# A change to a kernel

A Trainium2 kernel in raw Bass. Each change is traced through the code before it is run; then its result is given, and at the end why.

## The inputs

From the reference program:

~~~python
kernel_name = 'mk_gnn_resnorm_d4_gnn_r32_0ad430'
~~~

The reference program's inputs, by name, type and shape:

~~~text
x: float32 [3125, 128]
src: int32 [53125]
dst: int32 [53125]
edge_attr_20: float32 [53125, 20]
edge_attr_64: float32 [53125, 64]
edge_weight: float32 [53125]
L0_gnn_eps: float32 [4]
L0_gnn_W1: float32 [4, 32, 128]
L0_gnn_b1: float32 [4, 32]
L0_gnn_g1: float32 [4, 32]
L0_gnn_bt1: float32 [4, 32]
L0_gnn_W2: float32 [4, 32, 32]
L0_gnn_b2: float32 [4, 32]
L0_gnn_g2: float32 [4, 32]
L0_gnn_bt2: float32 [4, 32]
L0_gnn_W3: float32 [4, 128, 32]
L0_gnn_b3: float32 [4, 128]
L1_gnn_W1: float32 [128, 320]
L1_gnn_b1: float32 [128]
L1_gnn_W2: float32 [128, 128]
L1_gnn_b2: float32 [128]
L1_gnn_U1: float32 [128, 256]
L1_gnn_c1: float32 [128]
L1_gnn_U2: float32 [128, 128]
L1_gnn_c2: float32 [128]
L2_gnn_W1: float32 [3, 128, 256]
L2_gnn_W2: float32 [3, 256, 128]
L2_gnn_gamma: float32 [3, 256]
L2_gnn_beta: float32 [3, 256]
L2_gnn_t: float32 [3]
L3_gnn_W_in: float32 [128, 128]
L3_gnn_b_in: float32 [128]
L3_gnn_W_f: float32 [128, 20]
L3_gnn_b_f: float32 [128]
L3_gnn_W_out: float32 [128, 128]
L3_gnn_b_out: float32 [128]
~~~

## The kernel

This version passes the check below. Parts that the changes do not touch are left out, as marked.

~~~python
import numpy as np
import concourse.bass as bass
import concourse.mybir as mybir
from contextlib import ExitStack
F32, BF16, F16 = mybir.dt.float32, mybir.dt.bfloat16, mybir.dt.float16
I32, I16 = mybir.dt.int32, mybir.dt.int16
ALU = mybir.AluOpType
ACT = mybir.ActivationFunctionType
AX = mybir.AxisListType
N = 3125
E = 53125
D = 128
P = 125
NT = N // P
NC = E // P
CR = 85
CJ = NC // CR
WN = 20
NW = (N + WN - 1) // WN
# ... lines 20 to 24 left out
NKEY = NW
# ... lines 26 to 29 left out
NP = len(PIECES)
ACT_P = [0, 2, 4]
DVE_P = [1, 3, 5, 6]
GL, GH = 4, 32
FE, FR = 64, 20
ROW = 24
ONE_C, RCUT_C, DST_C, SRC_C = 20, 21, 22, 23
AL, AH = 3, 256
# ... lines 38 to 43 left out
SPLIT = 2048.0
# ... lines 45 to 48 left out
GIN_TURNS = 14
EARLY_BINS, FIRST_TILE = 4, 3
LOG2 = float(np.log(2.0))
EW, PAIR = 128, 2
PAIRS = -(-E // (PAIR * EW))
TP = PAIRS // 2
# ... lines 55 to 61 stand in the diff
class Steps:
    def __init__(self, eng, sem, base=0, apart=False):
        self.eng, self.sem, self.base, self.n, self.apart = eng, sem, base, 0, apart
    def __call__(self, ins):
        self.n += 1
        ins.then_inc(self.sem, 1)
        self.eng.wait_ge(self.sem, self.base + self.n)
        if self.apart:
            self.eng.nop(nofuse=True)
class Words:
    def __init__(self, region, at=0, end=None):
        self.region, self.at, self.end = region, at, end or region.shape[1]
    def __call__(self, rows, cols, dt=F32):
        words = cols if dt in (F32, I32) else (cols + 1) // 2
        ap = self.region[:, self.at:self.at + words]
        self.at += words
        assert self.at <= self.end, (self.at, self.end)
        return (ap if dt == F32 else ap.bitcast(dt))[0:rows, 0:cols]
def build(nc, a, out):
    ctx = ExitStack()
    with ctx, nc.allow_non_contiguous_dma(reason="small columns"):
        used, held = {}, []
        def sem(name):
            used[name] = used.get(name, 0) + 1
            held.append(nc.alloc_semaphore(f"{name}_{used[name]}"))
            return held[-1]
# ... lines 88 to 92 left out
        adj_all = ctx.enter_context(nc.sbuf_tensor("adj", [128, NT * N + WN - 5], F16))
        adj = adj_all[0:P, 0:NT * N].rearrange("p (s n) -> p s n", n=N)
        work = ctx.enter_context(nc.sbuf_tensor("work", [128, 4 * N], F32))
        extra = ctx.enter_context(nc.sbuf_tensor("extra", [128, 2048], F32))
        small = ctx.enter_context(nc.sbuf_tensor("small", [128, 1256], F32))
        ranges = ctx.enter_context(nc.sbuf_tensor("ranges", [1, RW], I32))
        ident = ctx.enter_context(nc.sbuf_tensor("ident", [128, 128], F32))
        pay = ctx.enter_context(nc.sbuf_tensor("pay", [P, 2 * SC * ROW], F32))
        ps = ctx.enter_context(nc.psum_tensor("ps", [128, 8, 512], F32))
        T = [work[:, k * N:(k + 1) * N] for k in range(4)]
        p_rows = nc.dram_tensor("p_rows", (N, D), F32, kind="Internal").ap()
# ... lines 104 to 107 left out
        over_d = nc.dram_tensor("over_d", (NC,), I32, kind="Internal").ap()
        x_kept = nc.dram_tensor("x_kept", (D, N), F32, kind="Internal").ap()
        G = dict(nc=nc, a=a, out=out, sem=sem, adj=adj, adj_all=adj_all[0:P, :], over_d=over_d, adj_words=adj_all[:, :].bitcast(F32), work=work, small=small, extra=extra,
# ... lines 111 to 120 left out
        first = mlp_first(G)
        phase(layernorm, early=first)
# ... lines 123 to 131 left out
def prepare(G, keep, ranks):
    nc, a, sem, work, ranges, ident, ps = (G[k] for k in ("nc", "a", "sem", "work", "ranges", "ident", "ps"))
    key_v, low_v, key_c, low_c, over_n = (keep[k] for k in ("key_v", "low_v", "key_c", "low_c", "over_n"))
    hi, before, rest = (ranks[k] for k in ("bins", "before", "upto"))
    over_d = G["over_d"]
    ROWS = CJ * P
    o_ = Words(work, 0, KEPT)
    dst_i, src_i = o_(CR, ROWS, I32), o_(CR, ROWS, I32)
# ... lines 140 to 143 left out
    keys, keym, start, extra = w_(CR, 2 * NKEY), w_(CR, 2 * NKEY), w_(CR, NW), w_(CR, NW)
    SLOTS = CJ + F - 1
# ... lines 146 to 152 left out
    s_rows, s_load, s_const, s_v = sem("rows_loaded"), sem("sources_loaded"), sem("constants_ready"), sem("vector_step")
# ... lines 154 to 157 left out
    HALF = F * NW // 2
    with nc.Block() as block:
        @block.sync
        def _(eng):
            eng.dma_start(dst_i, a["dst"].rearrange("(r c) -> r c", r=CR)).then_inc(s_rows, 16)
            eng.dma_start(src_i, a["src"].rearrange("(r c) -> r c", r=CR)).then_inc(s_rows, 16)
# ... lines 164 to 168 left out
        def _(eng):
            imprecise = dict(allow_small_or_imprecise_dtypes=True)
            step = Steps(eng, s_p)
            for out, size in ((lo, 0), (up, 1)):
                eng.iota(out, pattern=[[WN, NW]], base=WN * size, channel_multiplier=0,
                         **imprecise).then_inc(s_const, 1)
            eng.iota(chunk_id, pattern=[[1, CJ]], base=1, channel_multiplier=CJ, **imprecise).then_inc(s_const, 1)
            eng.iota(base_w, pattern=[[WBASE, NW]], base=0, channel_multiplier=0, **imprecise).then_inc(s_const, 1)
            eng.iota(win_id, pattern=[[1, NW + 1]], base=0, channel_multiplier=0, **imprecise).then_inc(s_const, 1)
            eng.memset(ident[:, :], 0.0)
            eng.memset(rest, 1.0).then_inc(s_const, 1)
            step(eng.memset(before, 1.0))
            eng.affine_select(out=ident[:, :], in_=ident[:, :], compare_op=ALU.not_equal, fill=1.0, base=0,
                              pattern=[[-1, 128]], channel_multiplier=1).then_inc(s_const, 1)
            eng.affine_select(out=before, in_=before, compare_op=ALU.is_gt, fill=0.0, base=0,
                              pattern=[[1, P]], channel_multiplier=-1)
            eng.affine_select(out=rest, in_=rest, compare_op=ALU.is_ge, fill=0.0, base=0,
                              pattern=[[-1, P]], channel_multiplier=1).then_inc(s_const, 1)
# ... lines 187 to 191 left out
        def _(eng):
            for b, h in MOVES:
                eng.wait_ge(s_moved, h + 1)
                eng.activation(low_v[:, h * HALF:(h + 1) * HALF], ps[0:P, b + 2, 0:HALF], ACT.Copy).then_inc(s_out, 1)
            eng.activation(low_c[:, 0:NC].rearrange("p (r j) -> p r j", j=CJ),
                           ps[0:P, 1, 0:NC].rearrange("p (j r) -> p r j", j=CJ), ACT.Copy).then_inc(s_out, 1)
        @block.tensor
        def _(eng):
            eng.wait_ge(s_const, 8)
# ... lines 201 to 217 left out
        def _(eng):
# ... lines 219 to 228 left out
            eng.wait_ge(s_const, 8)
# ... lines 230 to 285 left out
def adjacency(G, keep):
    nc, sem, work, ps, adj_all, adj, over_d = (
        G[k] for k in ("nc", "sem", "work", "ps", "adj_all", "adj", "over_d"))
# ... lines 289 to 308 left out
    s_const, s_code, s_used, s_kept = sem("constants_ready"), sem("hots_ready"), sem("hots_used"), sem("window_kept")
    s_over, s_x, s_sum, s_added = sem("list_loaded"), sem("listed_hot"), sem("listed_summed"), sem("listed_added")
    s_low = sem("remainders_turned")
    GV = WG * F
    def groups(eng, body):
# ... lines 314 to 320 left out
    with nc.Block() as block:
# ... lines 322 to 325 left out
        def _(eng):
            imprecise = dict(allow_small_or_imprecise_dtypes=True)
            eng.iota(code, pattern=[[1, WCOLS]], base=0, channel_multiplier=0, **imprecise).then_inc(s_const, 1)
            eng.iota(base_w, pattern=[[WBASE, NW]], base=0, channel_multiplier=0, **imprecise).then_inc(s_const, 1)
            eng.iota(code16, pattern=[[1, WCOLS]], base=0, channel_multiplier=0, **imprecise).then_inc(s_neg, 1)
            eng.memset(one, 1.0).then_inc(s_neg, 1)
            eng.memset(adj_all[:, NT * N:NT * N + WN - 5], 0.0).then_inc(s_const, 1)
            eng.iota(low_iota, pattern=[[1, P], [0, F]], base=0, channel_multiplier=0, **imprecise).then_inc(s_const, 1)
        @block.vector
        def _(eng):
# ... lines 336 to 338 left out
            eng.wait_ge(s_const, 4)
# ... lines 340 to 354 left out
            eng.wait_ge(s_kept, NW + 2 * WG)
            eng.wait_ge(s_over, 16)
            count = listed(eng)
            with eng.Fori(0, count) as i:
# ... lines 359 to 361 left out
                eng.tensor_scalar(code_x, code, base_w[:, bass.ds(w, 1)], key_c[:, bass.ds(c, 1)],
                                  ALU.add, ALU.is_equal).then_inc(s_x, 1)
# ... lines 364 to 367 left out
                last = adj_all[:, bass.ds(w * WN + (NT * N - N), WN)]
                eng.tensor_tensor(at, at, total[:, 0:NT - 1, :], ALU.add)
                eng.tensor_tensor(last, last, total[:, NT - 1, :], ALU.add).then_inc(s_added, 1)
# ... lines 371 to 373 left out
        def _(eng):
            for _ in range(2 * WG):
                eng.nop(nofuse=True).then_inc(s_kept, 1)
            def near(g, k):
# ... lines 378 to 381 left out
                eng.activation(ring[k][F - 1], far[i], ACT.Relu, scale=-1.0, bias=one).then_inc(s_near, 1)
# ... lines 383 to 385 left out
            def body(g, parity, n):
                for k in range(n):
# ... lines 388 to 393 left out
                    eng.activation(out, ps[0:P, parity * WG + k, 0:WCOLS].rearrange("p (s c) -> p s c", c=WN)[:, :, 0:cols],
                                   ACT.Copy).then_inc(s_kept, 1)
            groups(eng, body)
        @block.tensor
        def _(eng):
            for _ in range(GV):
                eng.nop(nofuse=True).then_inc(s_used, 1)
            def body(g, parity, n):
                for k in range(n):
                    eng.wait_ge(s_kept, g * WG + k + 1)
# ... lines 404 to 417 left out
def gin(G, ranks):
    nc, a, sem, small, ident, ps, adj, T = (G[k] for k in ("nc", "a", "sem", "small", "ident", "ps", "adj", "T"))
# ... lines 420 to 423 left out
    LONG, SHORT = COUNTS[0] * P, FULL * P
    assert COUNTS == [FULL + 1] + [FULL] * 3
    HALF = (LONG + 1) // 2
# ... lines 427 to 434 left out
    s_ = Words(small)
    place = s_(P, 2 * SC, I32)
    w1, w3 = s_(D, GH), s_(D, 4 * D)
# ... lines 438 to 444 left out
    stats, mv, sd, scale, shift, tmp = s_(D, 6 * 3), s_(D, 2), s_(D, 1), s_(D, 1), s_(D, 1), s_(D, 1)
# ... lines 446 to 453 left out
    l_ = Words(T[3], at_h, at_h + LONG)
# ... lines 455 to 462 left out
    X, S = T[1], T[2]
    bins, places_f, place_i, before, upto = (ranks[k] for k in ("bins", "places_f", "place_i", "before", "upto"))
    r_ = Words(T[2])
    total, steps, chosen = ([r_(P, n) for _ in range(2)] for n in (NC + 1, NC + 1, NC))
# ... lines 467 to 469 left out
    JOIN, ROWS, OWN = (ps[:, 7, 0:(GL - 1) * GH], ps[0:1, 7, 128:128 + (GL - 1) * GH],
# ... lines 471 to 491 left out
    s_x = sem("x_product_ready")
    s_clear, s_hot, s_rank, s_steps, s_scan = (sem(n) for n in (
# ... lines 494 to 496 left out
    with nc.Block() as block:
# ... lines 498 to 528 left out
        def _(eng):
# ... lines 530 to 535 left out
            for u in range(NT):
# ... lines 537 to 539 left out
                eng.tensor_tensor(places_f, places_f, chosen[u % 2], ALU.add).then_inc(s_placed, 1)
# ... lines 541 to 548 left out
        def _(eng):
# ... lines 550 to 552 left out
            for k in range(2):
                eng.memset(hot[k][:, 0:1], 0.0)
                eng.memset(hot[k][:, NC + 1:NC + 2], 0.0).then_inc(s_clear, 1)
            eng.memset(total[1][:, NC:NC + 1], 0.0).then_inc(s_clear, 1)
# ... lines 557 to 560 left out
            def place_bin(h):
# ... lines 562 to 564 left out
                else:
                    eng.wait_ge(s_clear, 3)
# ... lines 567 to 673 left out
            for g in GROUPS:
                c0, c1 = within_group(g, HALF, LONG)
                eng.wait_ge(s_x, 2 * g + 2)
# ... lines 677 to 679 left out
        def _(eng):
            def bin_steps(h):
# ... lines 682 to 684 left out
                eng.activation(steps[h % 2], ps[0:P, RANK[h], 0:NC + 1], ACT.Copy).then_inc(s_steps, 1)
# ... lines 686 to 688 left out
            for l in range(GL):
                for b, s0, s1 in halves:
                    eng.wait_ge(s_y, l * 2 + b + 1)
                    eng.activation((parts16 if l else parts)[:, s0:s1, 0:GH],
                                   ps[0:P, b, 0:(s1 - s0) * GH].rearrange("p (s c) -> p s c", c=GH),
                                   ACT.Copy).then_inc(s_hi, 1)
# ... lines 695 to 698 left out
                for j in ACT_P:
# ... lines 700 to 704 left out
                    eng.activation(S[0:tall, c0:c0 + cw], ps[0:tall, j, 0:cw], ACT.Copy).then_inc(s_sa, 1)
                if l == 0:
                    eng.wait_ge(s_wl, 1)
                for n in range(2):
# ... lines 709 to 715 left out
                    for tall, c0, c1 in RELUS:
                        eng.activation(h[0:tall, c0:c1], zb[0:tall, c0:c1], ACT.Relu, bias=shift[0:tall, :],
                                       scale=scale[0:tall, :]).then_inc(s_h[n], 1)
            for g in GROUPS:
                eng.wait_ge(s_x, 2 * g + 1)
# ... lines 721 to 723 left out
        def _(eng):
            def bin_counts(h):
                eng.wait_ge(s_clear, 2)
# ... lines 727 to 755 left out
            def spread(l, n):
                eng.wait_ge(s_var[n], l + 1)
                eng.matmul(MEAN, fold, mv[:, 0:1], start=True, stop=True).then_inc(s_mean[n], 1)
                eng.wait_ge(s_dev[n], l + 1)
                eng.matmul(VAR, fold, within, start=True, stop=True).then_inc(s_both[n], 1)
            for l in range(GL):
# ... lines 762 to 768 left out
                else:
                    for i in range(FULL + 1):
                        c1 = (i + 1) * P
                        eng.wait_ge(s_h[1], (l - 1) * NR + (1 if c1 <= HALF else 2 if c1 <= SHORT else 3))
# ... lines 773 to 847 left out
            for g in GROUPS:
                for side, (_, c0, c1) in enumerate(SIDES):
                    d0, d1 = within_group(g, c0, c1)
                    eng.wait_ge(s_h[1], (GL - 1) * NR + (3 if side else 1))
                    eng.matmul(ps[:, 2 * g + side, 0:d1 - d0], w3[:, g * D:(g + 1) * D], h[:, d0:d1],
                               start=True, stop=True).then_inc(s_x, 1)
def mlp_first(G):
    a, small = G["a"], G["small"]
    s_ = Words(small, PAIR * PAIRS)
    hot_all = s_(EW, 2 * PAIR * MW)
    s_(TP, VISITS)
    done = s_(1, PAIRS, I32)
    last = s_(TP, 2, I32)
    wa, wb = hot_all[:, 0:D], hot_all[:, D:2 * D]
# ... lines 862 to 868 stand in the diff
    ones, epsc, inv = s_(D, D), s_(D, 1), s_(P, NT)
    groups = [(g, range(4 * g, min(NT, 4 * g + 4))) for g in range((NT + 3) // 4)]
    z, d, sq = T[1], T[2], T[3]
    s_const, s_z, s_mean, s_d, s_sq = (sem(n) for n in ("constants_ready", "residual_added", "mean_ready",
# ... lines 873 to 879 stand in the diff
        def _(eng):
# ... lines 881 to 887 stand in the diff
            eng.memset(ones, 1.0 / D).then_inc(s_const, 1)
            for j, c0, cw in PIECES:
                eng.tensor_tensor(z[:, c0:c0 + cw], T[0][:, c0:c0 + cw], z[:, c0:c0 + cw], ALU.add).then_inc(s_z, 1)
            for j, c0, cw in PIECES:
                eng.wait_ge(s_mean, j + 1)
                eng.tensor_tensor(d[:, c0:c0 + cw], z[:, c0:c0 + cw], ps[:, j, 0:cw], ALU.subtract).then_inc(s_d, 1)
            eng.wait_ge(s_sd, 1)
            eng.reciprocal(inv, inv).then_inc(s_inv, 1)
# ... lines 896 to 902 stand in the diff
            for j, c0, cw in PIECES:
                eng.wait_ge(s_z, j + 1)
                eng.matmul(ps[:, j, 0:cw], ones, z[:, c0:c0 + cw], start=True, stop=True).then_inc(s_mean, 1)
            for s in range(NT):
                if s == 0 or (s * P + P - 1) // PW != (s * P - 1) // PW:
# ... lines 908 to 911 left out
            for g, tiles in groups:
                for i, s in enumerate(tiles):
                    ins = eng.matmul(ps[:, g, i * P:(i + 1) * P], inv[:, s:s + 1].to_broadcast([P, D]),
                                     ident[0:P, 0:P], start=True, stop=True)
                ins.then_inc(s_spread, 1)
        @block.scalar
        def _(eng):
# ... lines 919 to 921 left out
                eng.activation(sq[:, c0:c0 + cw], d[:, c0:c0 + cw], ACT.Square).then_inc(s_sq, 1)
            eng.wait_ge(s_const, 1)
            eng.wait_ge(s_var, 1)
            eng.activation(inv, ps[0:P, 7, 0:NT], ACT.Sqrt, bias=epsc[0:P, :]).then_inc(s_sd, 1)
def edge_mlp(G, first):
# ... lines 927 to 944 stand in the diff
    qw = work[:, QW_AT:R_AT]
    qw3 = qw.rearrange("p (w c) -> p w c", c=D)
    R = work[:, R_AT:4 * N]
    stage = {g: work[0:P, R_AT + 512 * g:R_AT + 512 * g + len(t) * D] for g, t in groups[1:]}
    stage[NGR - 1] = pay[0:P, 0:D]
# ... lines 950 to 957 stand in the diff
    iota_v = Words(small, PAIR * PAIRS + 2 * PAIR * MW)(TP, VISITS)
    visit = iota_v[0:1, :].bitcast(I32)
    done_f = done.bitcast(F32)
    s_ = Words(small, first["at"])
    group_id = s_(TP, 2)
    last_f = last.bitcast(F32)
    one16 = s_(TP, EW, BF16)
    PROD = [ps[0:EW, b, 0:PAIR * D] for b in range(2)]
# ... lines 966 to 972 stand in the diff
        "p_product", "p_read_out", "p_rows_written", "q_product", "q_read_out"))
    s_t, s_pass, s_count, s_tab, s_chosen, s_rel, s_clear = (sem(n) for n in (
        "table_step", "passed_ready", "passed_counted", "visits_ready", "pairs_chosen", "targets_by_visit", "sums_cleared"))
    s_km = [sem(f"edges_loaded_{b}") for b in range(KB)]
    s_g = [sem(f"rows_gathered_{b}") for b in range(RING)]
# ... lines 978 to 981 left out
    n_ = Words(small)
    w2, u1a, u1b = (n_(D, D) for _ in range(3))
    w2u = w2
    n_ = Words(small, EW * 5 + 32, EW * 5 + 32 + VISITS)
    u2, c1, c2, b2 = n_(D, D), n_(D, 1), n_(D, 1), n_(D, 1)
# ... lines 987 to 989 left out
    deg, update = T[1][0:1, :], T[1]
# ... lines 991 to 994 left out
    READ = VISITS - 4
    def visits_of(eng, v, n):
        at = visit[0:1, max(v, 0):min(v + n, VISITS)]
        _, words = nc.values_load_multi_w_load_instructions(
            at, engines=[eng.engine], min_val=0, max_val=(MT - 1) * 512 + PAIR * (PAIRS - 1),
            skip_runtime_bounds_check_because="each word is made of a pair below PAIRS and a tile below the tile count")
        return dict(zip(range(max(v, 0), min(v + n, VISITS)), words))
    WITHIN = "both parts of a visit's word are bounded by the way the table is made"
    def column_of(word):
        return nc.s_assert_within(word & 511, 0, PAIR * (PAIRS - 1), skip_runtime_bounds_check_because=WITHIN)
    def slot_of(word, slots):
        return nc.s_assert_within(word & (PAIR * (slots - 1)), 0, PAIR * (slots - 1),
                                  skip_runtime_bounds_check_because=WITHIN)
    def tile_of(word):
        return nc.s_assert_within(word >> 9, 0, MT - 1, skip_runtime_bounds_check_because=WITHIN)
# ... lines 1010 to 1026 stand in the diff
                    words = visits_of(eng, v, 8)
                c, b = column_of(words[v]), v % KB
                if v >= KB:
                    eng.wait_ge(s_prod, v - KB + 1)
                eng.dma_start(kmat[b][0:MW, :].bitcast(I32),
                              a["dst_all"].rearrange("(o e) -> o e", o=1)[:, bass.ds(c * EW, PAIR * EW)]
                              .to_broadcast([MW, PAIR * EW])).then_inc(s_km[b], 16)
                eng.dma_start(kmat[b][MW:128, :],
                              a["edge_attr_64"][:, bass.ds(c * EW, PAIR * EW)]).then_inc(s_km[b], 16)
            eng.wait_ge(s_gd, PAIRS)
# ... lines 1037 to 1040 left out
            for dst, src in ((u2, a["mlp_u2"]), (b2, a["mlp_b2"].rearrange("(c o) -> c o", o=1)),
                             (c1, a["mlp_c1"].rearrange("(c o) -> c o", o=1)),
                             (c2, a["mlp_c2"].rearrange("(c o) -> c o", o=1))):
                eng.dma_start(dst, src).then_inc(s_late_u, 16)
            eng.wait_ge(s_prod, VISITS)
            eng.dma_start(deg, deg_row).then_inc(s_deg, 16)
            eng.wait_ge(s_r, VISITS)
            eng.dma_start(x, x_kept[:, :]).then_inc(s_back, 16)
        @block.gpsimd
        def _(eng):
            imprecise = dict(allow_small_or_imprecise_dtypes=True)
            eng.iota(group_id, pattern=[[1, 2]], base=0, channel_multiplier=2, **imprecise).then_inc(s_const, 1)
# ... lines 1053 to 1086 stand in the diff
                        eng.nop(nofuse=True)
                    for k in range(PAIR):
                        at = (g % RING * PAIR + k) * D
                        c = g * PAIR + k
                        eng.indirect_dma_start(gathered[:, at:at + D], None, p_rows[:, :],
                                               bass.IndirectOffsetOnAxis(ap=src_i[:, c:c + 1], axis=0)
                                               ).then_inc(s_g[g % RING], 16)
                if g >= LAG:
                    eng.wait_ge(s_g[(g - LAG) % RING], 16 * PAIR * ((g - LAG) // RING + 1))
                    eng.nop(nofuse=True).then_inc(s_gd, 1)
        @block.vector
        def _(eng):
            step = Steps(eng, s_t)
            def tiles_of(out):
                step(eng.tensor_scalar(out, out, 1.0 / MW, 0.5 / MW - 0.5, ALU.mult, ALU.add))
                step(eng.tensor_scalar(out, out, MAGIC, -MAGIC, ALU.add, ALU.add))
            eng.wait_ge(s_const, 3)
            step(eng.tensor_copy(last_f, last))
            tiles_of(last_f)
            step(eng.tensor_tensor(last_f, last_f, group_id, ALU.add))
            for j in range(2):
                ins = eng.tensor_scalar(passed[:, j * VISITS:(j + 1) * VISITS], iota_v, last_f[:, j:j + 1], None,
                                        ALU.is_gt)
            ins.then_inc(s_pass, 1)
            step(eng.tensor_copy(done_f, done))
# ... lines 1112 to 1118 stand in the diff
                ins = eng.tensor_scalar(chosen[:, j * VISITS:(j + 1) * VISITS], PASSED[0:TP, :], group_id[:, j:j + 1],
                                        None, ALU.is_equal)
            ins.then_inc(s_chosen, 1)
            step(eng.tensor_scalar(iota_v[0:1, :], iota_v[0:1, :], 512.0, None, ALU.mult))
            eng.scalar_tensor_tensor(visit, PASSED[0:1, :], PAIR - 512.0, iota_v[0:1, :],
                                     ALU.mult, ALU.add).then_inc(s_tab, 1)
            eng.wait_ge(s_b1, 16)
            eng.wait_ge(s_qw, 1)
# ... lines 1127 to 1139 stand in the diff
            step(eng.tensor_scalar(tile_v, tile_v, float(MW), None, ALU.mult))
            eng.memset(one, 1.0)
            eng.tensor_scalar(minus_n, tile_v[0:MW, :], -1.0, node[:, 0:1], ALU.mult, ALU.subtract).then_inc(s_near, 1)
            eng.wait_ge(s_rel, 1)
            step(eng.tensor_tensor(rel3, REL.rearrange("p (k v) -> p k v", k=PAIR),
                                   tile_v.unsqueeze(1).to_broadcast([EW, PAIR, VISITS]), ALU.subtract))
            eng.nop(nofuse=True).then_inc(s_tab, 1)
            eng.wait_ge(s_clear, 1)
            def by_edge(v):
                if v >= 2:
                    eng.wait_ge(s_tot, v - 1)
                eng.tensor_tensor(hot[v % 2].rearrange("p (k m) -> p k m", k=PAIR),
                                  rel3[:, :, v:v + 1].to_broadcast([EW, PAIR, MW]),
                                  iota.unsqueeze(1).to_broadcast([EW, PAIR, MW]), ALU.is_equal).then_inc(s_hot, 1)
            def add(v, word):
                eng.wait_ge(s_gd, nc.s_assert_within((word & 511) >> 1, 0, PAIRS - 1,
# ... lines 1156 to 1170 left out
            for v in range(VISITS):
                if v % 8 == 6 and v + 2 < VISITS:
# ... lines 1173 to 1177 left out
                if v + 1 < VISITS:
                    by_edge(v + 1)
            collect(VISITS - 1, words[VISITS - 1])
            for j, c0, cw in PIECES:
                eng.wait_ge(s_o, j + 1)
# ... lines 1183 to 1195 stand in the diff
                eng.activation(kmat[b][0:MW, :], kmat[b][0:MW, :].bitcast(I32), ACT.Abs,
                               bias=minus_n[:, v:v + 1]).then_inc(s_dist, 1)
                eng.wait_ge(s_dist, v + 1)
                eng.activation(kmat[b][0:MW, :], kmat[b][0:MW, :], ACT.Relu, scale=-1.0, bias=one).then_inc(s_ht, 1)
            eng.wait_ge(s_near, 1)
            by_node(0)
            for v in range(VISITS):
                if v + 1 < VISITS:
# ... lines 1204 to 1207 left out
            eng.activation(w2u, FOLD, ACT.Copy).then_inc(s_folded, 1)
            eng.activation(b2u, FOLD_B, ACT.Copy).then_inc(s_folded, 1)
            for j, c0, cw in PIECES:
                eng.wait_ge(s_u, j + 1)
                eng.activation(R[:, c0:c0 + cw], ps[:, j, 0:cw], ACT.Relu, bias=c1).then_inc(s_uo, 1)
        @block.tensor
        def _(eng):
            for n, (g, tiles) in enumerate(groups):
# ... lines 1216 to 1222 stand in the diff
                    eng.wait_ge(s_q, n - 3)
                if n == 3:
                    eng.wait_ge(s_p, NGR)
                    eng.wait_ge(s_pass, 1)
                    for j in range(2):
                        tall = TP - j
                        ins = eng.matmul(PASSED, one16[0:tall, :], passed[0:tall, j * VISITS:(j + 1) * VISITS],
                                         start=j == 0, stop=j == 1)
                    ins.then_inc(s_count, 1)
                if n == 7:
                    eng.wait_ge(s_chosen, 1)
                    for k in range(PAIR):
                        for j in range(2):
                            at = (j * PAIR + k) * EW
                            ins = eng.matmul(REL[:, k * VISITS:(k + 1) * VISITS], targets[:, at:at + EW],
                                             chosen[:, j * VISITS:(j + 1) * VISITS], start=j == 0, stop=j == 1)
                    ins.then_inc(s_rel, 1)
                for i, w in enumerate(tiles):
                    tall = min(MW, N - w * MW)
                    ins = eng.matmul(ps[0:tall, 4 + g % 4, i * D:(i + 1) * D], x[:, w * MW:w * MW + tall], wb,
                                     start=True, stop=True)
# ... lines 1244 to 1250 stand in the diff
                b, w = v % KB, tile_of(word)
                eng.wait_ge(s_ht, v + 1)
                if v >= 2:
                    eng.wait_ge(s_add, v - 1)
                for k in range(PAIR):
# ... lines 1256 to 1279 left out
            eng.wait_ge(s_r, VISITS)
# ... lines 1281 to 1290 left out
            for j, c0, cw in PIECES:
                eng.wait_ge(s_uo, j + 1)
                eng.matmul(ps[:, j, 0:cw], u2, R[:, c0:c0 + cw], start=True, stop=True).then_inc(s_o, 1)
def genconv(G):
    nc, a, sem, small, ranges, ident, ps, adj, T, x_kept = (
        G[k] for k in ("nc", "a", "sem", "small", "ranges", "ident", "ps", "adj", "T", "x_kept"))
# ... lines 1297 to 1300 left out
    s_, x_, o_ = Words(small), Words(G["extra"]), Words(T[0])
# ... lines 1302 to 1308 left out
    w1 = s_(D, AH)
    vec = s_(D, 4)
    t_all = s_(D, AL)
    logits, ext, lim, top, spread = (s_(D, n) for n in (2, 2, 3, 3, 1))
# ... lines 1313 to 1315 left out
    stats, mv, sd, scale, shift, tmp, epsc = (s_(D, n) for n in (12 * NP, 2, 1, 2, 2, 1, 1))
# ... lines 1317 to 1323 left out
    groups = [(g, range(4 * g, min(NT, 4 * g + 4))) for g in range((NT + 3) // 4)]
    NGR = len(groups)
# ... lines 1326 to 1349 left out
    s_x, s_xa, s_xv, s_back = (sem(n) for n in ("x_product", "x_by_scalar", "x_by_vector", "x_restored"))
# ... lines 1351 to 1358 left out
    def x_ready(eng, l, j):
# ... lines 1360 to 1364 left out
        at = first + (end - first) % 4
# ... lines 1366 to 1386 left out
    with nc.Block() as block:
        @block.sync
        def _(eng):
            eng.dma_start(t_all, a["agg_t"].rearrange("(o l) -> o l", o=1).to_broadcast([D, AL])).then_inc(s_t, 16)
            eng.dma_start(x_kept[:, :], T[0]).then_inc(s_saved, 16)
# ... lines 1392 to 1412 left out
        def _(eng):
# ... lines 1414 to 1419 left out
            for l in range(AL):
                eng.wait_ge(s_spread, l + 1)
                eng.partition_all_reduce(top, lim, D, bass.bass_isa.ReduceOp.max).then_inc(s_top, 1)
                if l == 0:
# ... lines 1424 to 1426 left out
                    eng.wait_ge(s_tr, NGR)
                else:
                    eng.wait_ge(s_x, l * NP)
# ... lines 1430 to 1438 left out
        def _(eng):
# ... lines 1440 to 1447 left out
            eng.memset(spare.bitcast(I32)[:, SRC_C:ROW], N - 1).then_inc(s_spare, 1)
# ... lines 1449 to 1451 left out
            for l in range(AL):
# ... lines 1453 to 1462 left out
                for g in mine:
                    eng.wait_ge(s_tr, l * NGR + g + 1)
# ... lines 1465 to 1483 left out
                with eng.Fori(0, count) as b:
# ... lines 1485 to 1524 left out
                    def add_to_x(p, j, scale):
                        y, w = sum_of(p, j)
                        _, c0, cw = PIECES[j]
                        eng.scalar_tensor_tensor(y, y, scale, w, ALU.mult, ALU.mult).then_inc(s_num, 1)
# ... lines 1529 to 1579 left out
                def gathered(k):
# ... lines 1581 to 1616 left out
        def _(eng):
# ... lines 1618 to 1628 left out
            for l in range(AL):
# ... lines 1630 to 1639 left out
                with eng.Fori(0, count) as b:
                    r = b + before
                    def exponent(n):
# ... lines 1643 to 1646 left out
                        eng.activation(e[n % RINGS], of_node(ORDER[n][1]), ACT.Relu, bias=shift_s[0:P, :],
                                       scale=minus_t[0:P, l:l + 1]).then_inc(s_y, 1)
# ... lines 1649 to 1651 left out
                    def low(n):
# ... lines 1653 to 1658 left out
                        eng.activation(low_of_sum(s) if q else low_of_exp(s), e[n % RINGS], ACT.Copy,
                                       scale=SPLIT).then_inc(s_lo, 1)
# ... lines 1661 to 1705 left out
        def _(eng):
# ... lines 1707 to 1709 left out
            for l in range(AL):
# ... lines 1711 to 1724 left out
                with eng.Fori(0, count) as b:
# ... lines 1726 to 1729 left out
                    def product(p, s, j, last):
                        _, c0, cw = PIECES[j]
                        first = isinstance(s, int) and s == 0
# ... lines 1733 to 1785 left out
def interaction_store(G):
    free = Words(G["adj_words"])
    rows_t = free(EW, PAIR * PAIRS * ROW)
    last, done = free(TP, 2, I32), free(1, PAIRS, I32)
    w_in, b_in, w_out, b_out = free(D, D), free(EW, D), free(D, D), free(D, 1)
    return dict(free=free, rows_t=rows_t, last=last, done=done, w_in=w_in, b_in=b_in, w_out=w_out, b_out=b_out)
def fetch_rows(G, store, eng, queue, signal, rows_signal):
    a, edge_rows = G["a"], G["edge_rows"]
    er = edge_rows.rearrange("(p c) f -> p (c f)", p=EW)
    half = PAIR * PAIRS * ROW // 2
# ... lines 1796 to 1803 left out
    at = queue * half
    eng.dma_start(store["rows_t"][:, at:at + half], er[:, at:at + half]).then_inc(rows_signal, 16)
def interaction(G, store):
    nc, a, sem, work, small, ident, ps, T = (
        G[k] for k in ("nc", "a", "sem", "work", "small", "ident", "ps", "T"))
    h_rows = G["h_rows"]
    z, d, sq = T[1], T[2], T[3]
    free, rows_t, last, done, w_in, b_in, w_out, b_out = (store[k] for k in (
# ... lines 1812 to 1815 left out
    groups = [(g, range(4 * g, min(NT, 4 * g + 4))) for g in range((NT + 3) // 4)]
    NGR = len(groups)
    stage = [free(P, 4 * D) for _ in groups]
    by_slot = lambda t: t.rearrange("c (p s) -> c s p", s=NT)
    S = free(D, N)
    gathered = free(EW, SLOTS * PAIR * D)
    soft, msg, hot = ([free(EW, PAIR * n) for _ in range(DEPTH)] for n in (D, D, P))
    SIDE = 64
    TALL = SIDE + PAIR * ROW
# ... lines 1825 to 1827 left out
    iota, tile_v, w_f = free(EW, P), free(EW, EDGE_VISITS), free(TALL, 2 * PAIR * D)
    group_id, one16, passed, iota_v = free(TP, 2), free(TP, EW, BF16), free(TP, 2 * EDGE_VISITS, BF16), free(TP, EDGE_VISITS)
    visit = iota_v[0:1, :].bitcast(I32)
    s_ = Words(small)
    half = s_(D, 1)
# ... lines 1833 to 1837 left out
    s_const, s_wz, s_load, s_half = sem("constants_ready"), sem("weights_zeroed"), sem("weights_loaded"), sem("half_ready")
    s_rows, s_h, s_hrow = sem("rows_ready"), sem("h_read_out"), sem("h_rows_written")
    s_t, s_pass, s_count, s_tab, s_clear, s_one = (sem(n) for n in (
# ... lines 1841 to 1851 left out
    s_x = sem("x_ready")
# ... lines 1853 to 1855 left out
        at = visit[0:1, max(v, 0):min(v + n, EDGE_VISITS)]
# ... lines 1857 to 1868 left out
    with nc.Block() as block:
# ... lines 1870 to 1892 left out
        def _(eng):
            imprecise = dict(allow_small_or_imprecise_dtypes=True)
# ... lines 1895 to 2132 left out
    with nc.Block() as block:
        @block.sync
        def _(eng):
            for g, tiles in groups:
                c0, c1 = tiles[0] * P, (tiles[-1] + 1) * P
# ... lines 2138 to 2178 left out
        def _(eng):
# ... lines 2180 to 2200 left out
            for g, tiles in groups:
                c0, c1 = tiles[0] * P, (tiles[-1] + 1) * P
                eng.wait_ge(s_spread, g + 1)
                eng.tensor_tensor(y[:, c0:c1], d[:, c0:c1], ps[:, g, 0:c1 - c0], ALU.mult).then_inc(s_y, 1)
def layout(inputs):
# ... lines 2206 to 2209 left out
    src_all = np.concatenate([i["src"], np.zeros(over, np.int32)]).astype(np.int32)
    dst_all = np.concatenate([i["dst"], np.full(over, N, np.int32)]).astype(np.int32)
# ... lines 2212 to 2214 left out
    r = dict(x=i["x"].T, src=i["src"], dst=i["dst"], src_cols=cols(i["src"]), dst_cols=cols(i["dst"]),
             src_all=src_all.reshape(-1, EW).T, dst_all=dst_all,
# ... lines 2217 to 2224 left out
    r.update(gin_w2=blocks.reshape(D, GL * D), gin_w3=strips.reshape(D, 4 * D))
    for n in ("b1", "g1", "bt1", "b2", "g2", "bt2"):
        r["gin_" + n] = np.tile(i["L0_gnn_" + n].T, (4, 1))
    w1, u1 = i["L1_gnn_W1"].T, i["L1_gnn_U1"].T
    r.update(mlp_w1a=w1[:D], mlp_w1b=w1[D:2 * D], mlp_w1e=w1[2 * D:], mlp_b1=i["L1_gnn_b1"],
             mlp_w2=i["L1_gnn_W2"], mlp_b2=i["L1_gnn_b2"], mlp_u1a=u1[:D], mlp_u1b=u1[D:],
             mlp_c1=i["L1_gnn_c1"], mlp_u2=i["L1_gnn_U2"].T, mlp_c2=i["L1_gnn_c2"])
    gb = np.stack([i["L2_gnn_gamma"].reshape(AL, 2, D), i["L2_gnn_beta"].reshape(AL, 2, D)], axis=1)
    r.update(agg_w1=i["L2_gnn_W1"].transpose(1, 0, 2).reshape(D, AL * AH),
             agg_w2=i["L2_gnn_W2"].reshape(AL * 2, D, D).transpose(1, 0, 2),
             agg_vec=gb.transpose(3, 0, 1, 2).reshape(D, AL * 4), agg_t=i["L2_gnn_t"])
    r.update(int_w_in=i["L3_gnn_W_in"].T, int_b_in=i["L3_gnn_b_in"], int_w_f=i["L3_gnn_W_f"].T,
             int_b_f=i["L3_gnn_b_f"], int_w_out=i["L3_gnn_W_out"].T, int_b_out=i["L3_gnn_b_out"])
# ... lines 2238 to 2249 left out
~~~

## The check

Each version is built for the chip and then run in the instruction-level simulator with its race detector on. The run must end, and the outputs must be finite and agree with the reference within bounds. A version can fail by a data race, a semaphore race, a deadlock, NaN or inf, wrong values, a read of memory that it has not written, or a refusal by the build. The simulator fills memory that was never written with NaN and refuses most reads of bytes that still belong to an earlier tile. The race detector takes semaphore waits and drains, with what follows from them, as order. Queue order serves between TensorE's matmuls and transposes, except in the row-tile case below; on another engine it does not order a compute instruction's write after an earlier compute instruction's read, whatever the distance. It also counts as data races, when nothing orders them, two engines on one PSUM bank and 32-partition quadrant, reads included; two matmuls from different row tiles of one tiling mode into one bank and quadrant; and two Pool instructions in which different Q7 cores both read or both write the same 16 partitions, the cores being counted from each operand's start partition. A wait on an engine's compute instruction covers its earlier compute instructions. Most reads of SBUF or PSUM bytes last written under another tensor's name are refused, padding included.

## Change 1, to the kernel above

~~~diff
--- before.py
+++ after.py
@@ -55,7 +55,8 @@
 MW = 64
 MT = -(-N // MW)
 VISITS = PAIRS + MT - 1
-KB, RING, LAG = 3, 4, 2
+KB, RING, LAG = 3, 8, 2
+FIRST_PAIRS = 4
 EDGE_VISITS, SLOTS, DEPTH = PAIRS + NT - 1, 8, 4
 assert PAIRS == 2 * TP and VISITS == 256 and EDGE_VISITS % 8 == 0 and N - (MT - 1) * MW < MW
 RW = 6
@@ -862,7 +863,11 @@
     e3 = a["dst_all"][0:PAIR * EW * PAIRS].rearrange("(g e) -> g e", e=PAIR * EW)[:, PAIR * EW - 1:PAIR * EW]
     loads = ((wa, a["mlp_w1a"]), (wb, a["mlp_w1b"]), (last, e3.rearrange("(p j) e -> p (j e)", j=2)),
              (done, e3.rearrange("g e -> e g")))
-    return dict(hot_all=hot_all, done=done, last=last, wa=wa, wb=wb, loads=loads, at=s_.at)
+    src_i = Words(small)(EW, PAIR * PAIRS, I32)
+    targets = Words(G["extra"], FIRST_PAIRS * PAIR * D)(TP, 2 * PAIR * EW)
+    late = ((src_i, a["src_all"]), (targets.bitcast(I32), a["dst_all"].rearrange("(p e) -> p e", e=2 * PAIR * EW)))
+    return dict(hot_all=hot_all, done=done, last=last, wa=wa, wb=wb, loads=loads, at=s_.at, src_i=src_i, targets=targets,
+                late=late, x_kept=G["x_kept"])
 def layernorm(G, early=None):
     nc, sem, small, ident, ps, T = (G[k] for k in ("nc", "sem", "small", "ident", "ps", "T"))
     s_ = Words(small)
@@ -873,7 +878,7 @@
                                                         "centred", "squared"))
     s_var, s_sd, s_inv, s_spread = (sem(n) for n in ("variance_ready", "deviation_ready", "inverted",
                                                      "spread_over_channels"))
-    s_early = sem("mlp_weights_loaded")
+    s_early, s_x, s_kept = sem("mlp_weights_loaded"), sem("x_ready"), sem("x_kept")
     assert s_.at <= PAIR * PAIRS
     with nc.Block() as block:
         @block.sync
@@ -881,7 +886,17 @@
             if early:
                 for dst, src in early["loads"]:
                     eng.dma_start(dst, src).then_inc(s_early, 16)
-                eng.wait_ge(s_early, 16 * len(early["loads"]))
+                eng.dma_start(*early["late"][1]).then_inc(s_early, 16)
+                for g, tiles in groups:
+                    c0, c1 = tiles[0] * P, (tiles[-1] + 1) * P
+                    eng.wait_ge(s_x, g + 1)
+                    if g == 0:
+                        eng.dma_start(*early["late"][0]).then_inc(s_early, 16)
+                    if g % 2 or g == len(groups) - 1:
+                        c0 = c0 if g % 2 == 0 else c0 - 4 * P
+                        eng.dma_start(early["x_kept"][:, c0:c1], T[0][:, c0:c1]).then_inc(s_kept, 16)
+                eng.wait_ge(s_kept, 16 * ((len(groups) + 1) // 2))
+                eng.wait_ge(s_early, 16 * (len(early["loads"]) + 2))
         @block.vector
         def _(eng):
             eng.memset(epsc, EPS_LN)
@@ -896,7 +911,7 @@
             for g, tiles in groups:
                 c0, c1 = tiles[0] * P, (tiles[-1] + 1) * P
                 eng.wait_ge(s_spread, g + 1)
-                eng.tensor_tensor(T[0][:, c0:c1], d[:, c0:c1], ps[:, g, 0:c1 - c0], ALU.mult)
+                eng.tensor_tensor(T[0][:, c0:c1], d[:, c0:c1], ps[:, g, 0:c1 - c0], ALU.mult).then_inc(s_x, 1)
         @block.tensor
         def _(eng):
             eng.wait_ge(s_const, 1)
@@ -927,18 +942,20 @@
     nc, a, sem, work, small, ident, ps, T, p_rows, deg_row, x_kept, pay = (
         G[k] for k in ("nc", "a", "sem", "work", "small", "ident", "ps", "T", "p_rows", "deg_row", "x_kept", "pay"))
     x = T[0]
+    by_slot = x.rearrange("c (p s) -> c s p", s=NT)
     groups = [(g, range(4 * g, min(NT, 4 * g + 4))) for g in reversed(range((NT + 3) // 4))]
     quads = [(g, range(4 * g, min(MT, 4 * g + 4))) for g in reversed(range((MT + 3) // 4))]
     NGR, NQ = len(groups), len(quads)
     l_ = Words(work)
-    gathered = l_(EW, RING * PAIR * D)
+    gathered = G["extra"][0:EW, 0:RING * PAIR * D]
     rows = [l_(EW, PAIR * D) for _ in range(2)]
     kmat = [l_(128, PAIR * EW) for _ in range(KB)]
     tile_v = l_(EW, VISITS)
     node, iota, one = l_(MW, 1), l_(EW, MW), l_(MW, 1)
     minus_n = l_(MW, VISITS)
-    e_ = Words(G["extra"])
-    targets, chosen, rel = e_(TP, 2 * PAIR * EW), e_(TP, 2 * VISITS), e_(EW, PAIR * VISITS)
+    targets = first["targets"]
+    chosen = Words(G["extra"], FIRST_PAIRS * PAIR * D + 2 * PAIR * EW)(TP, 2 * VISITS)
+    rel = l_(EW, PAIR * VISITS)
     rel3 = rel.rearrange("p (k v) -> p k v", k=PAIR)
     QW_AT, R_AT = 4 * N - MT * MW - MT * D, 4 * N - MT * MW
     assert l_.at <= QW_AT
@@ -950,8 +967,7 @@
     HELD = 8
     h_ = Words(work, QW_AT + 2 * D, QW_AT + HELD * D)
     passed = h_(TP, 2 * VISITS, BF16)
-    s_ = Words(small)
-    src_i = s_(EW, PAIR * PAIRS, I32)
+    src_i = first["src_i"]
     hot_all, done, last, wa, wb = (first[k] for k in ("hot_all", "done", "last", "wa", "wb"))
     hot = [hot_all[:, b * PAIR * MW:(b + 1) * PAIR * MW] for b in range(2)]
     b1 = hot_all[0:MW, 0:D]
@@ -966,7 +982,7 @@
     SUM = [ps[:, 4 + b, 0:MW] for b in range(2)]
     PASSED = ps[0:EW, 3, 0:VISITS]
     REL = ps[0:EW, 2, 0:PAIR * VISITS]
-    s_b1, s_kept, s_src, s_dst = (sem(n) for n in ("bias_loaded", "x_kept", "sources_loaded", "targets_loaded"))
+    s_b1 = sem("bias_loaded")
     s_const, s_place, s_qw, s_w1e, s_late = (sem(n) for n in (
         "constants_ready", "places_ready", "tile_cleared", "w1e_loaded", "late_w1e_loaded"))
     s_rows, s_p, s_prow, s_qrow, s_q = (sem(n) for n in (
@@ -1010,17 +1026,15 @@
     def rows_out(eng, n):
         g, tiles = groups[n]
         eng.wait_ge(s_p, n + 1)
-        eng.dma_start(p_rows.rearrange("(s p) c -> p s c", p=P)[:, tiles[0]:tiles[-1] + 1, :],
+        eng.dma_start(p_rows.rearrange("(p s) c -> p s c", p=P)[:, tiles[0]:tiles[-1] + 1, :],
                       stage[g].rearrange("p (s c) -> p s c", c=D)).then_inc(s_prow, 16)
     with nc.Block() as block:
         @block.sync
         def _(eng):
-            eng.dma_start(src_i, a["src_all"]).then_inc(s_src, 16)
-            eng.dma_start(targets.bitcast(I32), a["dst_all"].rearrange("(p e) -> p e", e=2 * PAIR * EW)).then_inc(s_dst, 16)
+            eng.dma_start(qw3[FE:128, HELD, :], a["mlp_w1e"]).then_inc(s_w1e, 16)
             for n in range(0, NGR, 2):
                 rows_out(eng, n)
             eng.wait_ge(s_qrow, NQ)
-            eng.wait_ge(s_kept, 16)
             eng.wait_ge(s_tab, 1)
             for v in range(VISITS):
                 if v % 8 == 0:
@@ -1053,34 +1067,19 @@
             eng.iota(iota_v, pattern=[[1, VISITS]], base=0, channel_multiplier=0, **imprecise).then_inc(s_const, 1)
             eng.memset(one16, 1.0).then_inc(s_const, 1)
             eng.memset(qw3[0:MW, MT - 1, :], 0.0).then_inc(s_qw, 1)
-            def spread(w0, w1):
-                eng.tensor_copy(qw3[FE:128, w0:w1, :],
-                                qw3[FE:128, HELD:HELD + 1, :].to_broadcast([FE, w1 - w0, D])).then_inc(s_late, 1)
-            half = (HELD + 1 + MT) // 2
-            eng.wait_ge(s_const, 3)
-            eng.wait_ge(s_qw, 1)
-            eng.wait_ge(s_w1e, 16)
-            spread(HELD + 1, half)
             eng.wait_ge(s_rows, NGR)
             eng.dma_start(b1, a["mlp_b1"].rearrange("(o c) -> o c", o=1).to_broadcast([MW, D])).then_inc(s_b1, 16)
-            eng.wait_ge(s_late, 1)
-            spread(half, MT)
-            eng.wait_ge(s_count, 1)
-            eng.wait_ge(s_late, 2)
-            eng.wait_ge(s_qrow, NQ)
-            eng.wait_ge(s_kept, 16)
-            spread(0, HELD)
-            eng.wait_ge(s_late, 3)
-            eng.wait_ge(s_qrow, NQ)
-            eng.wait_ge(s_kept, 16)
-            eng.iota(node, pattern=[[0, 1]], base=0, channel_multiplier=1, **imprecise).then_inc(s_place, 1)
-            eng.iota(iota, pattern=[[1, MW]], base=0, channel_multiplier=0, **imprecise).then_inc(s_place, 1)
-            eng.iota(tile_v, pattern=[[1, VISITS]], base=0, channel_multiplier=0, **imprecise).then_inc(s_place, 1)
-            eng.wait_ge(s_src, 16)
-            eng.wait_ge(s_tab, 1)
             eng.wait_ge(s_prow, 16 * NGR)
             for g in range(PAIRS + LAG):
+                if g == FIRST_PAIRS:
+                    eng.wait_ge(s_qrow, NQ)
+                    eng.iota(node, pattern=[[0, 1]], base=0, channel_multiplier=1, **imprecise).then_inc(s_place, 1)
+                    eng.iota(iota, pattern=[[1, MW]], base=0, channel_multiplier=0, **imprecise).then_inc(s_place, 1)
+                    eng.iota(tile_v, pattern=[[1, VISITS]], base=0, channel_multiplier=0, **imprecise).then_inc(s_place, 1)
+                    eng.wait_ge(s_rel, 1)
                 if g < PAIRS:
+                    if g == RING:
+                        eng.wait_ge(s_tab, 1)
                     if g >= RING:
                         n = eng.value_load(done[0:1, g - RING:g - RING + 1], min_val=1, max_val=VISITS)
                         eng.wait_ge(s_add, nc.s_assert_within(n, 1, VISITS))
@@ -1112,7 +1111,6 @@
             tiles_of(done_f)
             step(eng.scalar_tensor_tensor(done_f, iota_v[0:1, 0:PAIRS], 1.0, done_f, ALU.add, ALU.add))
             step(eng.tensor_copy(done, done_f))
-            eng.wait_ge(s_dst, 16)
             eng.tensor_copy(targets, targets.bitcast(I32))
             eng.wait_ge(s_count, 1)
             for j in range(2):
@@ -1127,13 +1125,9 @@
             for n, (g, tiles) in enumerate(quads):
                 w0, n_w, tall = tiles[0], len(tiles), min(MW, N - tiles[0] * MW)
                 eng.wait_ge(s_qrow, n + 1)
-                if w0 == 0:
-                    eng.wait_ge(s_kept, 16)
                 eng.tensor_tensor(qw3[0:tall, w0:w0 + n_w, :],
                                   ps[0:tall, 4 + g % 4, 0:n_w * D].rearrange("p (s c) -> p s c", c=D),
                                   b1[0:tall, :].unsqueeze(1).to_broadcast([tall, n_w, D]), ALU.add).then_inc(s_q, 1)
-            eng.wait_ge(s_prow, 16 * NGR)
-            eng.memset(R, 0.0).then_inc(s_clear, 1)
             eng.wait_ge(s_place, 3)
             eng.wait_ge(s_tab, 1)
             step(eng.tensor_tensor(tile_v, tile_v, PASSED, ALU.subtract))
@@ -1183,13 +1177,22 @@
                 eng.tensor_scalar(update[:, c0:c0 + cw], ps[:, j, 0:cw], c2, None, ALU.add)
         @block.scalar
         def _(eng):
-            eng.dma_start(qw3[FE:128, HELD, :], a["mlp_w1e"]).then_inc(s_w1e, 16)
             for n, (g, tiles) in enumerate(groups):
                 eng.wait_ge(s_rows, n + 1)
                 eng.activation(stage[g], ps[0:P, g % 4, 0:len(tiles) * D], ACT.Copy).then_inc(s_p, 1)
                 if n % 2 == 1:
                     rows_out(eng, n)
-            eng.dma_start(x_kept[:, :], x).then_inc(s_kept, 16)
+            def spread(w0, w1):
+                eng.activation(qw3[FE:128, w0:w1, :], qw3[FE:128, HELD:HELD + 1, :].to_broadcast([FE, w1 - w0, D]),
+                               ACT.Copy).then_inc(s_late, 1)
+            eng.wait_ge(s_qw, 1)
+            eng.wait_ge(s_w1e, 16)
+            spread(HELD + 1, MT)
+            eng.wait_ge(s_prow, 16 * NGR)
+            eng.activation(R, ident[:, 0:1].to_broadcast([D, MT * MW]), ACT.Copy, scale=0.0).then_inc(s_clear, 1)
+            eng.wait_ge(s_count, 1)
+            eng.wait_ge(s_qrow, NQ)
+            spread(0, HELD)
             def by_node(v):
                 b = v % KB
                 eng.wait_ge(s_km[b], 32 * (v // KB + 1))
@@ -1216,7 +1219,7 @@
                 if n >= 4:
                     eng.wait_ge(s_p, n - 3)
                 for i, s in enumerate(tiles):
-                    ins = eng.matmul(ps[0:P, g % 4, i * D:(i + 1) * D], x[:, s * P:(s + 1) * P], wa, start=True, stop=True)
+                    ins = eng.matmul(ps[0:P, g % 4, i * D:(i + 1) * D], by_slot[:, s, :], wa, start=True, stop=True)
                 ins.then_inc(s_rows, 1)
             for n, (g, tiles) in enumerate(quads):
                 if n >= 4:
@@ -1244,7 +1247,7 @@
                 ins.then_inc(s_qrow, 1)
             eng.wait_ge(s_q, NQ)
             eng.wait_ge(s_w1e, 16)
-            eng.wait_ge(s_late, 3)
+            eng.wait_ge(s_late, 2)
             eng.wait_ge(s_tab, 1)
             eng.nop(nofuse=True)
             def products(v, word):
~~~

### Trace

1. Hunks in order.
- Constants: `RING` 4 to 8, new `FIRST_PAIRS = 4`.
- `mlp_first`: `src_i` at `small` words 0 on, `targets` at `extra` word 1024, and a `late` pair of loads.
- `layernorm`: semaphores `s_x` and `s_kept`; the sync queue loads `targets`, loads `src_i` at `g == 0`, and stores `T[0]` to `x_kept` in pieces; the last vector op increments `s_x`.
- `edge_mlp` layout: `gathered` becomes `extra[0:128, 0:2048]`, `chosen` moves within `extra`, `rel` moves to `work`, and `by_slot` is added.
- `p_rows` changes to a `(p s)` row order, with the matching matmul operand.
- `s_src`, `s_dst` and the old `s_kept` go, with their waits; the `mlp_w1e` load moves to sync.
- Pool: the spreads leave, and the iotas move inside the gather loop at `g == 4`.
- Vector: the memset of `R` leaves. Scalar: two spreads and the clear of `R` arrive.
- PE: `s_late` threshold 3 becomes 2.

2. Sizes. N = 3125, P = 125, NT = 25, and E / 256 gives PAIRS = 208 and TP = 104. MT = 49 and VISITS = 256, which agrees with the assert. `gathered` takes 8*2*128 = 2048 words, all of `extra`. `targets` takes 1024..1536 and `chosen` 1536..2048. In `work`, `l_` takes 512 + 768 + 256 + 1 + 64 + 1 + 256 + 512 = 2370 words, and QW_AT = 12500 - 3136 - 6272 = 3092. All of it fits.

3. `src_i` in `small`. `Words(small)(EW, PAIR * PAIRS, I32)` is `small[0:128, 0:416]`. `layernorm` also begins with `s_ = Words(small)`, then `ones, epsc, inv = s_(D, D), s_(D, 1), s_(P, NT)`: `ones` is 0..128, `epsc` is word 128, and `inv` is 129..154 on rows 0..125. The assert `s_.at <= PAIR * PAIRS` compares 154 with 416; it protects the weights above 416, not these words. Question: is every reader of `ones`, `epsc` and `inv` finished when the `src_i` load is issued?

4. Trips of the sync loop. `groups` here ascends, g = 0..6. At g = 0 the queue executes `eng.wait_ge(s_x, g + 1)`, so s_x >= 1, and then `eng.dma_start(*early["late"][0])`, the `src_i` load. s_x reaches 1 when the vector engine finishes the multiply for g = 0, which waited only for `s_spread` >= 1.

`ones` is read by the mean matmuls (and possibly in lines left out), all earlier on PE. `epsc` is read by the Sqrt before `s_sd`. Both therefore precede the first multiply.

`inv` differs. PE runs `for g, tiles in groups:` with `inv[:, s:s+1].to_broadcast([P, D])` as an operand. Group 0 reads columns 0..3, group 1 columns 4..7, a middle group (3) columns 12..15, and group 6 column 24. s_spread = 1 means only that group 0's four matmuls are done. The matmuls of groups 1 to 6, 21 of them, follow in program order, and nothing connects them to s_x = 1. The loop is printed whole, and no line in it waits for or signals the sync queue.

5. Could another edge order them? The sync queue waits on s_x alone before the load. The vector engine's s_x >= 1 covers its own earlier instructions and whatever they awaited, which stops at s_spread = 1. PE in-order completion says that earlier matmuls are done, and nothing about later ones. The Trainium skill's page on the architecture says that the engines run in parallel and meet only through semaphores. So the DMA write to `small` words 133..154, rows 0..125, is unordered against PE reads of `inv` in groups 1 to 6. Those are the same bytes and one access is a write. The late DMA start may let the real reads finish first, but timing is not order.

6. Remaining `layernorm` counts. The kept pieces go out at g = 1, 3, 5 (each 1000 columns, c0 back by 500) and at g = 6 with 125 columns: four DMAs, against `16 * ((7 + 1) // 2)` = 64. `s_early` gets 4 + 1 + 1 loads, 96, and the wait is 16*6 = 96. Each piece is stored after s_x covers it. The `targets` load writes `extra`, which the printed `layernorm` does not use. These close.

7. `p_rows`. Matmul slot s takes nodes p*25 + s through `by_slot[:, s, :]`, and `stage[g]` holds [p, s, c]. The store view `(p s) c -> p s c` places that at row p*25 + s. Node numbering is preserved.

8. The ring. Trips g = 0..3 gather into `extra` 0..1024, below `targets`. At g = 4 Pool waits `s_rel`, after the REL matmuls that read `targets` and `chosen`; slots 4..7 then overwrite them. At g = 8, `s_tab` >= 1 makes `done` valid before `value_load(done[0:1, 0:1])`. The old wait on `s_tab` before the loop is not needed for `src_i`, which was loaded in the previous phase.

9. Deadlock check. `s_rel` needs PE at n = 7, hence `s_q` >= 4 and `s_chosen`. The vector adds need `s_b1`, which Pool issues before the gather loop, and `s_qw`, also earlier. `s_count` comes at n = 3 and needs `s_p` = 7 and `s_pass`. Pool's `s_prow` needs rows from sync and scalar, both at their start. No cycle appears.

10. Regions over `x`. The iotas and `rel` lie in `T[0]`. Pool waits `s_qrow` >= NQ before the iotas, and the vector write of `rel` follows `s_place` and `s_rel`. QW tile 0 begins at word 3092, below 3125; `spread(0, HELD)` waits `s_qrow` >= NQ, and the last vector quad waits for the same count. `passed` lies under tiles 2..5, and scalar waits `s_count` before covering it. The clear of `R` waits `s_prow` = 16*7, so the stages were stored. It multiplies finite `ident` by 0. Two `s_late` increments meet the new threshold of 2.

11. Weighing. Layout, counts and waits in `edge_mlp` hold. The fault is the `src_i` load issued at the first group, into the words of `inv` that PE still reads for six more groups. The missing order exists on every schedule, and it comes in the phase before all the other changed code. Wrong values could follow if the load landed early, but the race detector reports the unordered pair first. The forecast is a data race in `layernorm` between that DMA write and the spread matmuls.

Verdict before the run: it fails with a data race (chance of passing: 5 in 100).

### Result

The version failed with a data race.

~~~text
RaceCondition: Single-core race (core 0)
WRITE(small) without proper synchronization with prior op READ(small) which is PE instruction #1606, but this WRITE is only synchronized with PE instructions through #1605. The current op is SDMA packets on HWDGE queue of SP (qSPDynamicHW) engines 0,1,2,3,4,5,6,7,8,9,10,11,12,13,14,15 (#82 on engine 0).
Prior Instruction I-3342 :  PE Matmult out=[dt.float32@ps_set+512:[[4096, 128], [1, 125]]] in=[dt.float32@ident_set:[[128, 125], [1, 125]], dt.float32@small_set+133:[[1256, 125], [0, 128]]] start_tensor_calc=True stop_tensor_calc=True tile_size=(128, 128) tile_position=(0, 0) 
Current Instruction I-3234 :  SP DMACopy wait:S[x_ready_1]>=1 out=[dt.int32@small_set:[[1256, 128], [1, 416]]] in=[dt.int32@src_all_set:[[416, 128], [1, 416]]] queue=qSPDynamicHW mode=Copy oob_is_err=True cce_op=AluOpType.bypass single_packet=False ant_dge_precooked=True  update:S[mlp_weights_loaded_1]+=16
~~~

## Trying a fix

Step 4 found this: the SP load that waits only for x_ready >= 1 writes small words 0 to 416, while PE #1606 reads inv from word 133, column 4, for group 1. The load has to follow the last group's matmuls; the last s_x count supplies that.

~~~diff
--- before.py
+++ after.py
@@ -891,5 +891,5 @@
                     c0, c1 = tiles[0] * P, (tiles[-1] + 1) * P
                     eng.wait_ge(s_x, g + 1)
-                    if g == 0:
+                    if g == len(groups) - 1:
                         eng.dma_start(*early["late"][0]).then_inc(s_early, 16)
                     if g % 2 or g == len(groups) - 1:
~~~

At g = 6 the queue has waited for s_x >= 7. The seventh multiply waited for s_spread >= 7, so every read of inv is complete, and the reads of ones and epsc come before it. The load is still issued once, so s_early still reaches 96 and no new wait can deadlock. The remaining risk is a second fault in edge_mlp, whose moved buffers and waits this run may not have reached; a recount of them shows none. Chance of passing: 86 in 100.

The patched version passed the check.

The pass confirms that issuing the load at the last group orders it after every read of `inv`, and that no second fault shows in the simulator; the patched version was not run on a chip. It cures the fault. It gives up the load's overlap with groups 1 to 6 but keeps it in `layernorm`. The cause's "words 0 to 416" is one too many: 416 words are 0 to 415.

## Why change 1 failed

The deciding rule, from the Trainium skill's architecture page, is that engines run in parallel and synchronise only through semaphores. Before the change the `src_i` load stood at the head of `edge_mlp`'s sync block, a later block than `layernorm`'s reads, and that protected `inv`. On a chip the same order is missing, so integer indices could overwrite `inv` before PE reads it. The load's start-up time may hide this; not run.

The trace in hindsight. Steps 4 and 5 decided it, and they hold.

Step 10 has one false statement: "`passed` lies under tiles 2..5". It is 512 BF16 values, 256 words from `QW_AT + 2 * D`, so tiles 2 and 3; the wait on `s_count` covers them all the same. Step 11 also says that the fault comes in the phase before all the other changed code; the `targets` load and the `x_kept` stores are changed code in the same phase, `layernorm`.

The patched version differs from the failing one only in the group at which the load is issued, and it passed, which settles in the simulator the doubts closed in steps 6 to 10. The trace named no second fault.

To carry over. When a load is moved earlier into a buffer whose words an earlier phase still uses, list the last read and the last write of each overlapped name, and check that what orders the load covers them, the last group's as well as the first's.
